# A change to a kernel

A Trainium2 kernel in raw Bass. Each change is traced through the code before it is run; then its result is given, and at the end why.

## The inputs

The reference program's inputs, by name, type and shape:

~~~text
dense_ctx: float32 [512, 16]
ids: int32 [512, 26]
tbl_0: float32 [12500, 32]
tbl_1: float32 [12500, 32]
tbl_2: float32 [1000, 32]
tbl_3: float32 [125000, 32]
tbl_4: float32 [12500, 32]
tbl_5: float32 [125000, 32]
tbl_6: float32 [1000, 32]
tbl_7: float32 [1000, 32]
tbl_8: float32 [12500, 32]
tbl_9: float32 [1000, 32]
tbl_10: float32 [1250, 32]
tbl_11: float32 [12500, 32]
tbl_12: float32 [125000, 32]
tbl_13: float32 [125000, 32]
tbl_14: float32 [1250, 32]
tbl_15: float32 [125000, 32]
tbl_16: float32 [1000, 32]
tbl_17: float32 [12500, 32]
tbl_18: float32 [1250, 32]
tbl_19: float32 [125000, 32]
tbl_20: float32 [12500, 32]
tbl_21: float32 [1250, 32]
tbl_22: float32 [125000, 32]
tbl_23: float32 [1250, 32]
tbl_24: float32 [1250, 32]
tbl_25: float32 [1250, 32]
W_top1: float32 [272, 512]
b_top1: float32 [512]
W_top2: float32 [512, 256]
b_top2: float32 [256]
W_top3: float32 [256, 1]
L0_rec_W1: float32 [128, 26, 26]
L0_rec_b1: float32 [128]
L0_rec_W2: float32 [128, 128, 26]
L0_rec_b2: float32 [128]
~~~

## The kernel

This version passes the check below.

~~~python
from contextlib import ExitStack
import concourse.bass as bass
from concourse import mybir
F32 = mybir.dt.float32
I32 = mybir.dt.int32
ALU = mybir.AluOpType
ACT = mybir.ActivationFunctionType
P = 128
EMB = 32
FIELDS = 26
HALF = FIELDS // 2
SHIFTS = HALF // 2 + 1
WRAP = SHIFTS - 1
HPAIR = HALF * SHIFTS
PAIRS = 2 * HPAIR + 1
C1 = PAIRS - P
C, D = (0, 5), (5, 6)
JLOW = 11
def inside(group, first):
    f0, size = group
    rows = []
    for d in range(size):
        rows.append((first, f0, d, size - d))
        first += size - d
    return rows
PC = inside(C, HPAIR)
PD = inside(D, PC[-1][0] + 1)
PONE = PD[-1][0] + 1
PCD = PONE + 1
PE_ = [PCD + C[1] * D[1], PCD + C[1] * D[1] + JLOW + 1]
assert PONE == P - 1 and PE_[1] + HALF == PAIRS
ONE = FIELDS
JW = FIELDS + 1
J1 = JW - JLOW
H = 128
BATCH = 512
TILES = BATCH // P
QUADS = 4
GROUPS = P // QUADS
GSTEP = 4
STEPS = GROUPS // GSTEP
NSTEP = GSTEP * QUADS
COL_A = P + 64
COL_B = COL_A + HALF
PCOLS = COL_B + HALF + WRAP
M1 = 64 + HALF
GRAM = J1 // 2
GSLOTS = 4
BANDS = [(64, 0, 4, 0), (96, 4, 4, 0), (0, 8, 3, 1), (32, 11, 2, 1)]
K1 = 96 + HALF
PARTS = [(0, 13, COL_A), (13, 20, COL_B), (20, 26, COL_B + 7)]
WARM = 24
D_CTX = 16
N_TOP1 = 512
N_TOP2 = 256
MT1 = N_TOP1 // P
MT2 = N_TOP2 // P
def dlrm_tower(nc, dense_ctx, ids, tables, W_top1, b_top1, W_top2, b_top2, W_top3, W1, b1, W2, b2, out):
    with ExitStack() as ctx:
        def sb(name, shape, dt=F32):
            return ctx.enter_context(nc.sbuf_tensor(name, shape, dt))
        def sem(name):
            return ctx.enter_context(nc.semaphore(name))
        w1 = sb("w1", [P, FIELDS, FIELDS])
        w2 = sb("w2", [P, H, FIELDS])
        wt1 = sb("wt1", [P, 2, N_TOP1])
        wt1c = sb("wt1c", [D_CTX, N_TOP1])
        wt2 = sb("wt2", [P, MT1, N_TOP2])
        vec = sb("vec", [10, P])
        dctx = sb("dctx", [P, TILES, D_CTX])
        ident = sb("ident", [P, P])
        ones = sb("ones", [P, P])
        vecT = sb("vecT", [P, 10])
        b2x32 = sb("b2x32", [P, 1])
        dctxT = sb("dctxT", [D_CTX, BATCH])
        w2t = sb("w2t", [P, FIELDS, H])
        w1ab = sb("w1ab", [P, HALF, HALF])
        w1s = sb("w1s", [P, PAIRS])
        ct = [sb(f"ct{s}", [P, HALF, HALF, HALF]) for s in range(2)]
        folded = sb("folded", [P, FIELDS, PAIRS])
        v0 = sb("v0", [P, FIELDS, H])
        v1 = sb("v1", [P, GRAM, H])
        w1sT0 = sb("w1sT0", [P, H])
        w1c = sb("w1c", [P, GSLOTS, H])
        idx = [sb(f"idx{i}", [P, FIELDS], I32) for i in range(2)]
        rows = sb("rows", [P, FIELDS, EMB])
        prod = sb("prod", [P, GROUPS, PCOLS])
        diag = sb("diag", [P, GROUPS, JW, QUADS])
        t0 = sb("t0", [P, JW, P])
        t1 = sb("t1", [P, GRAM + GSLOTS, P])
        z = [sb(f"z{i}", [P, P]) for i in range(2)]
        h1 = sb("h1", [P, MT1, P])
        h2 = sb("h2", [P, MT2, P])
        y = sb("y", [1, BATCH])
        bank = [ctx.enter_context(nc.psum_tensor(f"bank{i}", [P, 512], F32)) for i in range(8)]
        MOM = [(bank[0], bank[1]), (bank[2], bank[3])]
        Z1, Z2, L1, L2 = bank[4], bank[5], bank[6], bank[7]
        SETUP_BANKS = 6
        s_w1, s_w2, s_vec, s_ctx, s_wt = (sem(n) for n in ("s_w1", "s_w2", "s_vec", "s_ctx", "s_wt"))
        s_idx = [sem(f"s_idx{i}") for i in range(2)]
        s_got = [sem(f"s_got{i}") for i in range(3)]
        s_ident = sem("s_ident")
        s_pad = sem("s_pad")
        s_dv = sem("s_dv")
        s_w1s = sem("s_w1s")
        s_cross = sem("s_cross")
        s_su = sem("s_su")
        s_sf = sem("s_sf")
        s_turn = [sem(f"s_turn{i}") for i in range(3)]
        s_dup = sem("s_dup")
        s_diag = sem("s_diag")
        s_pa = sem("s_pa")
        s_pb = sem("s_pb")
        s_mom = sem("s_mom")
        s_e1 = sem("s_e1")
        s_e0 = sem("s_e0")
        s_eg = sem("s_eg")
        s_z = sem("s_z")
        s_zs = sem("s_zs")
        s_l1 = sem("s_l1")
        s_h1 = sem("s_h1")
        s_l2 = sem("s_l2")
        s_h2 = sem("s_h2")
        s_l3 = sem("s_l3")
        s_y = sem("s_y")
        s_out = sem("s_out")
        s_go = sem("s_go")
        setup = [("vec", 0, 1)]
        setup += [("w2t", j, min(4, FIELDS - j)) for j in range(0, FIELDS, 4)]
        setup += [("fold", j, 2) for j in range(0, FIELDS, 2)]
        setup += [("ctA", x, min(3, HALF - x)) for x in range(0, HALF, 3)]
        setup += [("ctB", x, min(3, HALF - x)) for x in range(0, HALF, 3)]
        setup += [("ctx", 0, TILES)]
        setup += [("wabT", b, n) for _, b, n, _ in BANDS]
        setup += [("w1sT", 0, 2)]
        setup += [("v0", j, min(4, FIELDS - j)) for j in range(HALF, FIELDS, 4)]
        setup += [("v1", x, min(4, J1 - 1 - x)) for x in range(0, J1 - 1, 4)]
        setup += [("v0", j, min(4, HALF - j)) for j in range(0, HALF, 4)]
        where = {}
        for q, (kind, first, n) in enumerate(setup):
            where[kind, first] = q + 1
        done = {kind: where[kind, first] for kind, first, n in setup}
        block = ctx.enter_context(nc.Block())
        @block.sync
        def _(sp):
            ids_v = ids.rearrange("(t p) f -> t p f", p=P)
            for i in range(2):
                sp.dma_start(idx[i][:], ids_v[i]).then_inc(s_idx[i], 16)
            sp.dma_start(w1[:], W1).then_inc(s_w1, 16)
            sp.dma_start(w2[:, 0:H // 2, :], W2[:, 0:H // 2, :]).then_inc(s_w2, 16)
            sp.dma_start(wt1[:], W_top1[0:2 * H, :].rearrange("(c p) n -> p c n", p=P)).then_inc(s_wt, 16)
            sp.dma_start(wt1c[:], W_top1[2 * H:2 * H + D_CTX, :]).then_inc(s_wt, 16)
            sp.dma_start(wt2[:], W_top2.rearrange("(c p) n -> p c n", p=P)).then_inc(s_wt, 16)
            for i in range(2):
                for part, (f0, f1, _) in enumerate(PARTS):
                    sp.wait_ge(s_got[part], 16 * (f1 - f0) * (i + 1))
                sp.dma_start(idx[i][:], ids_v[2 + i]).then_inc(s_idx[i], 16)
            sp.wait_ge(s_y, TILES)
            sp.dma_start(out.rearrange("(o b) c -> o (b c)", o=1), y[:]).then_inc(s_out, 16)
            sp.wait_ge(s_out, 16)
        @block.gpsimd
        def _(pool):
            nc.gpsimd.memset(ones[:], 1.0).then_inc(s_ident, 1)
            pool.wait_ge(s_ident, 1)
            nc.gpsimd.affine_select(out=ident[:], in_=ones[:], compare_op=ALU.is_equal, fill=0.0, base=0,
                                    pattern=[[-1, P]], channel_multiplier=1).then_inc(s_ident, 1)
            with nc.gpsimd.Fori(0, TILES // 2) as u:
                for i in range(2):
                    pool.wait_ge(s_idx[i], u * 16 + 16)
                    for part, (f0, f1, _) in enumerate(PARTS):
                        pool.wait_ge(s_turn[part], u * 2 + i + 1)
                        pool.sem_inc(s_go, 1)
                        for f in range(f0, f1):
                            pool.indirect_dma_start(
                                rows[:, f, :], None, tables[f],
                                bass.IndirectOffsetOnAxis(ap=idx[i][:, f:f + 1], axis=0)).then_inc(s_got[part], 16)
        @block.tensor
        def _(pe):
            pe.sem_inc(s_mom, STEPS)
            pe.sem_inc(s_z, 1)
            pe.wait_ge(s_ident, 2)
            for _ in range(WARM):
                nc.tensor.matmul(L2[:, 0:P], ident[:], ident[:], start=True, stop=True)
            for q, (kind, x0, n) in enumerate(setup):
                ps = bank[q % SETUP_BANKS]
                if q >= SETUP_BANKS:
                    pe.wait_ge(s_sf, q - SETUP_BANKS + 1)
                if kind == "vec":
                    pe.wait_ge(s_vec, 80)
                    mm = nc.tensor.transpose(ps[:, 0:10], vec[:], ident[0:10, 0:10])
                elif kind == "ctx":
                    pe.wait_ge(s_ctx, 16)
                    for i in range(n):
                        mm = nc.tensor.transpose(ps[0:D_CTX, i * P:(i + 1) * P], dctx[:, i, :], ident[:])
                elif kind == "w2t":
                    if x0 == 0:
                        pe.wait_ge(s_w2, 32)
                    for i in range(n):
                        mm = nc.tensor.transpose(ps[:, i * H:(i + 1) * H], w2[:, :, x0 + i], ident[:])
                elif kind == "fold":
                    if x0 == 0:
                        pe.wait_ge(s_w1s, 2)
                        pe.wait_ge(s_sf, done["w2t"])
                    for i in range(n):
                        mm = nc.tensor.matmul(ps[:, i * PAIRS:(i + 1) * PAIRS], w2t[:, x0 + i, :], w1s[:],
                                              start=True, stop=True)
                elif kind in ("ctA", "ctB"):
                    lo = 0 if kind == "ctA" else HALF
                    rhs = w1ab[:] if kind == "ctA" else w1ab[:].rearrange("h b a -> h a b")
                    for i in range(n):
                        mm = nc.tensor.matmul(ps[:, i * HALF * HALF:(i + 1) * HALF * HALF], w2t[:, lo + x0 + i, :], rhs,
                                              start=True, stop=True)
                elif kind == "wabT":
                    for i in range(n):
                        mm = nc.tensor.transpose(ps[0:HALF, i * H:(i + 1) * H], w1ab[:, x0 + i, :], ident[:])
                elif kind == "w1sT":
                    nc.tensor.transpose(ps[:, 0:H], w1s[:, 0:P], ident[:])
                    mm = nc.tensor.transpose(ps[0:C1, H:2 * H], w1s[:, P:PAIRS], ident[:])
                elif kind == "v0":
                    pe.wait_ge(s_cross, 2 if x0 >= HALF else 3)
                    for i in range(n):
                        mm = nc.tensor.transpose(ps[:, i * H:(i + 1) * H], folded[:, x0 + i, 0:P], ident[:])
                elif kind == "v1":
                    for i in range(n):
                        mm = nc.tensor.transpose(ps[0:C1, i * H:(i + 1) * H], folded[:, JLOW + x0 + i, P:PAIRS], ident[:])
                mm.then_inc(s_su, 1)
            pe.wait_ge(s_sf, len(setup))
            pe.wait_ge(s_pad, 1)
            pe.wait_ge(s_wt, 48)
            def moments(t):
                pe.wait_ge(s_diag, t * 12 + 12)
                pe.wait_ge(s_pa, t + 1)
                for s in range(STEPS):
                    m0, m1 = MOM[s % 2]
                    pe.wait_ge(s_pb, t * STEPS + s + 1)
                    if s >= 2:
                        pe.wait_ge(s_e0, t * STEPS + s - 1)
                        pe.wait_ge(s_eg, t * STEPS + s - 1)
                    for g in range(GSTEP):
                        G = s * GSTEP + g
                        mov = diag[:, G, :, :].rearrange("p j r -> p (j r)")
                        nc.tensor.matmul(m0[:, g * P:g * P + JW * QUADS], prod[:, G, 0:P], mov, start=True, stop=True)
                        mm = nc.tensor.matmul(m1[0:M1, g * J1 * QUADS:(g + 1) * J1 * QUADS], prod[:, G, P:P + M1],
                                              mov[:, JLOW * QUADS:], start=True, stop=True)
                    mm.then_inc(s_mom, 1)
            def z2_first(t):
                pe.wait_ge(s_e0, t * STEPS + STEPS)
                for j in range(FIELDS):
                    nc.tensor.matmul(Z2[:, 0:P], v0[:, j, :], t0[:, j, :], start=j == 0, stop=False)
            def z2_rest_z1(t):
                for x in range(GRAM):
                    k = slice(0, C1 if x == GRAM - 1 else 64 + C1)
                    nc.tensor.matmul(Z2[:, 0:P], v1[k, x, :], t1[k, x, :], start=False, stop=x == GRAM - 1)
                nc.tensor.matmul(Z1[:, 0:P], w1sT0[:], t0[:, ONE, :], start=True, stop=False)
                pe.wait_ge(s_eg, t * STEPS + STEPS)
                for x in range(GSLOTS):
                    mm = nc.tensor.matmul(Z1[:, 0:P], w1c[0:K1, x, :], t1[0:K1, GRAM + x, :], start=False,
                                          stop=x == GSLOTS - 1)
                mm.then_inc(s_z, 1)
            def mlp1(t):
                for m in range(MT1):
                    cols = slice(m * P, (m + 1) * P)
                    if m == 0:
                        pe.wait_ge(s_zs, t * 2 + 2)
                    nc.tensor.matmul(L1[:, cols], wt1c[:, cols], dctxT[:, bass.ds(t * P, P)], start=True, stop=False)
                    nc.tensor.matmul(L1[:, cols], wt1[:, 0, cols], z[0][:], start=False, stop=False)
                    mm = nc.tensor.matmul(L1[:, cols], wt1[:, 1, cols], z[1][:], start=False, stop=True)
                mm.then_inc(s_l1, 1)
            def mlp2(t):
                for m in range(MT2):
                    cols = slice(m * P, (m + 1) * P)
                    for c in range(MT1):
                        if m == 0:
                            pe.wait_ge(s_h1, t * MT1 + c + 1)
                        mm = nc.tensor.matmul(L2[:, cols], wt2[:, c, cols], h1[:, c, :], start=c == 0, stop=c == MT1 - 1)
                mm.then_inc(s_l2, 1)
            def mlp3(t):
                pe.wait_ge(s_h2, t * MT2 + MT2)
                for c in range(MT2):
                    mm = nc.tensor.matmul(L1[0:1, 0:P], vecT[:, 8 + c:9 + c], h2[:, c, :], start=c == 0, stop=c == MT2 - 1)
                mm.then_inc(s_l3, 1)
            moments(0)
            z2_first(0)
            z2_rest_z1(0)
            with nc.tensor.Fori(1, TILES) as t:
                moments(t)
                mlp1(t - 1)
                z2_first(t)
                mlp2(t - 1)
                z2_rest_z1(t)
                mlp3(t - 1)
            mlp1(TILES - 1)
            mlp2(TILES - 1)
            mlp3(TILES - 1)
        @block.scalar
        def _(act):
            act.dma_start(w2[:, H // 2:H, :], W2[:, H // 2:H, :]).then_inc(s_w2, 16)
            act.dma_start(vec[0:1, :], b1.rearrange("(o n) -> o n", o=1)).then_inc(s_vec, 16)
            act.dma_start(vec[1:2, :], b2.rearrange("(o n) -> o n", o=1)).then_inc(s_vec, 16)
            act.dma_start(vec[2:6, :], b_top1.rearrange("(o n) -> o n", n=P)).then_inc(s_vec, 16)
            act.dma_start(vec[6:8, :], b_top2.rearrange("(o n) -> o n", n=P)).then_inc(s_vec, 16)
            act.dma_start(vec[8:10, :], W_top3.rearrange("(o n) c -> o (n c)", n=P)).then_inc(s_vec, 16)
            act.dma_start(dctx[:], dense_ctx.rearrange("(t p) c -> p t c", p=P)).then_inc(s_ctx, 16)
            for q, (kind, x0, n) in enumerate(setup):
                ps = bank[q % SETUP_BANKS]
                act.wait_ge(s_su, q + 1)
                if kind == "vec":
                    ins = nc.scalar.copy(vecT[:], ps[:, 0:10])
                elif kind == "ctx":
                    ins = nc.scalar.copy(dctxT[:].rearrange("c (t g r) -> c t r g", t=TILES, r=QUADS),
                                         ps[0:D_CTX, 0:BATCH].rearrange("c (t r g) -> c t r g", t=TILES, r=QUADS))
                elif kind == "w2t":
                    ins = nc.scalar.copy(w2t[:, x0:x0 + n, :], ps[:, 0:n * H].rearrange("p (j h) -> p j h", h=H))
                elif kind == "fold":
                    ins = nc.scalar.copy(folded[:, x0:x0 + n, :],
                                         ps[:, 0:n * PAIRS].rearrange("p (j q) -> p j q", q=PAIRS))
                elif kind in ("ctA", "ctB"):
                    ins = nc.scalar.copy(ct[kind == "ctB"][:, x0:x0 + n, :, :].rearrange("p x b a -> p (x b a)"),
                                         ps[:, 0:n * HALF * HALF])
                elif kind == "wabT":
                    if x0 == 0:
                        act.wait_ge(s_pad, 1)
                    band, slot = next((band, slot) for band, b, _, slot in BANDS if b == x0)
                    ins = nc.scalar.copy(w1c[band:band + HALF, slot:slot + n, :],
                                         ps[0:HALF, 0:n * H].rearrange("p (j h) -> p j h", h=H))
                elif kind == "w1sT":
                    nc.scalar.copy(w1sT0[:], ps[:, 0:H])
                    ins = nc.scalar.copy(w1c[0:C1, 0, :], ps[0:C1, H:2 * H])
                elif kind == "v0":
                    ins = nc.scalar.copy(v0[:, x0:x0 + n, :], ps[:, 0:n * H].rearrange("p (j h) -> p j h", h=H))
                elif kind == "v1":
                    if x0 == 0:
                        act.wait_ge(s_pad, 1)
                    src = ps[0:C1, 0:n * H].rearrange("p (j h) -> p j h", h=H)
                    slot = x0 // 2
                    nc.scalar.copy(v1[0:C1, slot:slot + (n + 1) // 2, :], src[:, 0:n:2, :])
                    ins = nc.scalar.copy(v1[64:64 + C1, slot:slot + n // 2, :], src[:, 1:n:2, :])
                ins.then_inc(s_sf, 1)
            def fill_diag(t):
                act.wait_ge(s_mom, t * STEPS + STEPS)
                for part, (f0, f1, col) in enumerate(PARTS):
                    act.wait_ge(s_turn[part], t + 2)
                    for r in range(QUADS):
                        q = slice(32 * r, 32 * r + 32)
                        nc.scalar.copy(diag[q, :, f0:f1, r], prod[q, :, col:col + f1 - f0]).then_inc(s_diag, 1)
            def copy_moments(t):
                for s in range(STEPS):
                    m0, m1 = MOM[s % 2]
                    n = slice(s * NSTEP, (s + 1) * NSTEP)
                    act.wait_ge(s_mom, t * STEPS + STEPS + s + 1)
                    if s == 0:
                        act.wait_ge(s_z, t + 1)
                    def view(m, p, js, width):
                        return m[0:p, 0:GSTEP * width].rearrange("p (g j r) -> p j g r", g=GSTEP, r=QUADS)[:, js]
                    def dst(x, p0, p, js):
                        return x[p0:p0 + p, js, n].rearrange("p j (g r) -> p j g r", r=QUADS)
                    w = J1 * QUADS
                    nc.scalar.copy(dst(t1, 0, C1, slice(0, GRAM)), view(m1, C1, slice(0, J1, 2), w))
                    nc.scalar.copy(dst(t1, 64, C1, slice(0, GRAM - 1)), view(m1, C1, slice(1, J1 - 1, 2), w))
                    nc.scalar.copy(dst(t1, 0, C1, slice(GRAM, GRAM + 1)),
                                   view(m1, C1, slice(J1 - 1, J1), w)).then_inc(s_e1, 1)
                    nc.scalar.copy(dst(t0, 0, P, slice(0, JW)), view(m0, P, slice(0, JW), P)).then_inc(s_e0, 1)
            def copy_z(t):
                act.wait_ge(s_z, t + 2)
                nc.scalar.copy(z[0][:], Z1[:, 0:P]).then_inc(s_zs, 1)
                nc.scalar.activation(z[1][:], Z2[:, 0:P], ACT.Identity, bias=b2x32[:, 0:1]).then_inc(s_zs, 1)
            def relu1(t):
                act.wait_ge(s_l1, t + 1)
                for m in range(MT1):
                    nc.scalar.activation(h1[:, m, :], L1[:, m * P:(m + 1) * P], ACT.Relu,
                                         bias=vecT[:, 2 + m:3 + m]).then_inc(s_h1, 1)
            def relu2(t):
                act.wait_ge(s_l2, t + 1)
                for m in range(MT2):
                    nc.scalar.activation(h2[:, m, :], L2[:, m * P:(m + 1) * P], ACT.Relu,
                                         bias=vecT[:, 6 + m:7 + m]).then_inc(s_h2, 1)
            def copy_y(t):
                act.wait_ge(s_l3, t + 1)
                nc.scalar.copy(y[0:1, bass.ds(t * P, P)].rearrange("p (r g) -> p r g", r=QUADS),
                               L1[0:1, 0:P].rearrange("p (g r) -> p r g", r=QUADS)).then_inc(s_y, 1)
            fill_diag(0)
            copy_moments(0)
            fill_diag(1)
            copy_z(0)
            with nc.scalar.Fori(1, TILES - 1) as t:
                copy_moments(t)
                relu1(t - 1)
                fill_diag(t + 1)
                relu2(t - 1)
                copy_y(t - 1)
                copy_z(t)
            copy_moments(TILES - 1)
            relu1(TILES - 2)
            relu2(TILES - 2)
            copy_y(TILES - 2)
            copy_z(TILES - 1)
            relu1(TILES - 1)
            relu2(TILES - 1)
            copy_y(TILES - 1)
        @block.vector
        def _(dve):
            chain = [0]
            def link(ins):
                chain[0] += 1
                ins.then_inc(s_dv, 1)
            def linked():
                dve.wait_ge(s_dv, chain[0])
            for part in range(3):
                dve.sem_inc(s_turn[part], 1)
            dve.wait_ge(s_w1, 16)
            nc.vector.tensor_tensor(w1ab[:], w1[:, 0:HALF, HALF:FIELDS].rearrange("h a b -> h b a"),
                                    w1[:, HALF:FIELDS, 0:HALF], ALU.add).then_inc(s_w1s, 1)
            w1f = w1[:].rearrange("h i l -> h (i l)")
            step = FIELDS + 1
            def diagonal(i, l, n):
                a = i * FIELDS + l
                return w1f[:, a:a + (n - 1) * step + 1:step]
            for d in range(SHIFTS):
                c, k, o = d * HALF, HALF - d, HALF
                if d == 0:
                    nc.vector.tensor_copy(w1s[:, c:c + HALF], diagonal(o, o, HALF))
                    continue
                nc.vector.tensor_tensor(w1s[:, c:c + k], diagonal(o, o + d, k), diagonal(o + d, o, k), ALU.add)
                nc.vector.tensor_tensor(w1s[:, c + k:c + HALF], diagonal(o + k, o, d), diagonal(o, o + k, d), ALU.add)
            for c, o, d, n in PC + PD:
                if d == 0:
                    nc.vector.tensor_copy(w1s[:, c:c + n], diagonal(o, o, n))
                else:
                    nc.vector.tensor_tensor(w1s[:, c:c + n], diagonal(o, o + d, n), diagonal(o + d, o, n), ALU.add)
            nc.vector.tensor_tensor(w1s[:, PCD:PE_[0]].rearrange("h (c d) -> h c d", d=D[1]), w1[:, 0:D[0], D[0]:JLOW],
                                    w1[:, D[0]:JLOW, 0:D[0]].rearrange("h d c -> h c d"), ALU.add)
            for x, c in zip((JLOW, JLOW + 1), PE_):
                nc.vector.tensor_tensor(w1s[:, c:c + x], w1[:, x, 0:x], w1[:, 0:x, x], ALU.add)
                nc.vector.tensor_copy(w1s[:, c + x:c + x + 1], w1[:, x, x:x + 1])
            dve.wait_ge(s_sf, where["vec", 0])
            nc.vector.tensor_scalar(b2x32[:], vecT[:, 1:2], float(EMB), None, ALU.mult)
            nc.vector.tensor_copy(w1s[:, PONE:PONE + 1], vecT[:, 0:1]).then_inc(s_w1s, 1)
            link(nc.vector.memset(w1c[:], 0.0))
            link(nc.vector.memset(v1[32:64, :, :], 0.0))
            link(nc.vector.memset(prod[:, :, PAIRS:COL_A], 0.0))
            link(nc.vector.memset(prod[:, :, PONE], 1.0))
            link(nc.vector.memset(diag[:], 0.0))
            link(nc.vector.memset(t1[:, GRAM:GRAM + GSLOTS, :], 0.0))
            link(nc.vector.memset(t1[32:64, 0:GRAM, :], 0.0))
            linked()
            for r in range(QUADS):
                ins = nc.vector.memset(diag[32 * r:32 * r + 32, :, ONE, r], 1.0)
            ins.then_inc(s_pad, 1)
            def fields_in(t, part):
                f0, f1, col = PARTS[part]
                dve.wait_ge(s_got[part], (t + 1) * (16 * (f1 - f0)))
                nc.vector.transpose(prod[:, :, col:col + f1 - f0].rearrange("p g f -> p f g"),
                                    rows[:, f0:f1, :]).then_inc(s_turn[part], 1)
            def half_a(t):
                dve.wait_ge(s_mom, t * STEPS + STEPS)
                fields_in(t, 0)
                dve.wait_ge(s_turn[0], t + 2)
                products_a(nc.vector, prod).then_inc(s_pa, 1)
            def half_b(t):
                fields_in(t, 1)
                dve.wait_ge(s_turn[1], t + 2)
                nc.vector.tensor_copy(prod[:, :, COL_B + HALF:COL_B + HALF + WRAP],
                                      prod[:, :, COL_B:COL_B + WRAP]).then_inc(s_dup, 1)
                fields_in(t, 2)
            def steps(t):
                dve.wait_ge(s_turn[2], t + 2)
                dve.wait_ge(s_dup, t + 1)
                for s in range(STEPS + 2):
                    if s < STEPS:
                        products_b(nc.vector, prod, s * GSTEP, GSTEP).then_inc(s_pb, 1)
                    if s >= 2:
                        m1 = MOM[s % 2][1]
                        dve.wait_ge(s_mom, t * STEPS + STEPS + s - 1)
                        dve.wait_ge(s_e1, t * STEPS + s - 1)
                        if s == 2:
                            dve.wait_ge(s_z, t + 1)
                        n = slice((s - 2) * NSTEP, (s - 1) * NSTEP)
                        for p0, b, nb, slot in BANDS:
                            ins = nc.vector.tensor_copy(
                                t1[p0:p0 + HALF, GRAM + slot:GRAM + slot + nb, n].rearrange("p j (g r) -> p j g r", r=QUADS),
                                m1[64:64 + HALF, 0:GSTEP * J1 * QUADS].rearrange(
                                    "p (g j r) -> p j g r", g=GSTEP, r=QUADS)[:, HALF - JLOW + b:HALF - JLOW + b + nb])
                        ins.then_inc(s_eg, 1)
            def add_all(terms):
                for second in range(2):
                    for dest, *term in terms:
                        if term[second] is not None:
                            ins = nc.vector.tensor_tensor(dest, dest, term[second], ALU.add)
                    if not second:
                        link(ins)
                        linked()
                ins.then_inc(s_cross, 1)
            half_a(0)
            dve.wait_ge(s_sf, where["fold", HALF - 1])
            add_all(low_terms(folded))
            dve.wait_ge(s_sf, done["ctA"])
            add_all(cross_a(folded, ct[0]))
            half_b(0)
            dve.wait_ge(s_sf, done["ctB"])
            add_all(cross_b(folded, ct[1]))
            steps(0)
            with nc.vector.Fori(1, TILES) as t:
                half_a(t)
                half_b(t)
                steps(t)
def with_dims(ap, *dims):
    return bass.AP(tensor=ap.tensor, offset=ap.offset, ap=[list(ap.ap[0])] + [list(d) for d in dims])
def weight(folded, j, pair, *dims):
    return with_dims(folded[:, j, pair:pair + 1], *[(dj * PAIRS + dp, n) for dj, dp, n in dims])
def low_terms(folded):
    terms = []
    nd = D[1]
    for col, o, d, n in PC:
        terms.append((weight(folded, D[0], col, (1, 0, nd), (0, 1, n)),
                      weight(folded, o + d, PCD + o * nd, (0, 1, nd), (1, nd, n)),
                      weight(folded, o, PCD + (o + d) * nd, (0, 1, nd), (1, nd, n)) if d else None))
    for col, o, d, n in PD:
        terms.append((weight(folded, 0, col, (1, 0, C[1]), (0, 1, n)),
                      weight(folded, o + d, PCD, (0, nd, C[1]), (1, 1, n)),
                      weight(folded, o, PCD + d, (0, nd, C[1]), (1, 1, n)) if d else None))
    e_src = (0, PE_[1] - PE_[0], 2)
    e_dst = (1, 0, 2)
    for col, o, d, n in PC + PD:
        terms.append((weight(folded, JLOW, col, e_dst, (0, 1, n)),
                      weight(folded, o + d, PE_[0] + o, e_src, (1, 1, n)),
                      weight(folded, o, PE_[0] + o + d, e_src, (1, 1, n)) if d else None))
    terms.append((weight(folded, JLOW, PCD, e_dst, (0, nd, C[1]), (0, 1, nd)),
                  weight(folded, D[0], PE_[0], e_src, (0, 1, C[1]), (1, 0, nd)),
                  weight(folded, 0, PE_[0] + D[0], e_src, (1, 0, C[1]), (0, 1, nd))))
    terms.append((weight(folded, JLOW, PE_[0], e_dst, (0, 1, JLOW)),
                  weight(folded, 0, PE_[0] + JLOW, e_src, (1, 0, JLOW)), None))
    terms.append((weight(folded, JLOW + 1, PE_[1], (0, 1, JLOW)),
                  weight(folded, 0, PE_[1] + JLOW + 1, (1, 0, JLOW)), None))
    return terms
def crossed(ct, x, a, *dims):
    return with_dims(ct[:, x, 0, a:a + 1], (HALF, HALF), *[(dx * HALF * HALF + da, n) for dx, da, n in dims])
def cross_a(folded, ct):
    def dest(col, *dims):
        return weight(folded, HALF, col, (1, 0, HALF), *dims)
    terms = []
    for col, o, d, n in PC + PD:
        terms.append((dest(col, (0, 1, n)), crossed(ct, o + d, o, (1, 1, n)),
                      crossed(ct, o, o + d, (1, 1, n)) if d else None))
    terms.append((dest(PCD, (0, D[1], C[1]), (0, 1, D[1])),
                  crossed(ct, D[0], 0, (0, 1, C[1]), (1, 0, D[1])),
                  crossed(ct, 0, D[0], (1, 0, C[1]), (0, 1, D[1]))))
    for x, col in zip((JLOW, JLOW + 1), PE_):
        terms.append((dest(col, (0, 1, x + 1)), crossed(ct, x, 0, (0, 1, x + 1)), None))
        terms.append((dest(col, (0, 1, x)), None, crossed(ct, 0, x, (1, 0, x))))
    return terms
def cross_b(folded, ct):
    terms = []
    for d in range(SHIFTS):
        for i, n, up in ((0, HALF - d, d), (HALF - d, d, d - HALF)):
            if n:
                terms.append((weight(folded, 0, d * HALF + i, (1, 0, HALF), (0, 1, n)),
                              crossed(ct, i + up, i, (1, 1, n)), crossed(ct, i, i + up, (1, 1, n)) if d else None))
    return terms
def products_a(eng, prod):
    def field(f, n=1):
        return prod[:, :, COL_A + f:COL_A + f + n]
    for col, o, d, n in PC + PD:
        eng.tensor_tensor(prod[:, :, col:col + n], field(o, n), field(o + d, n), ALU.mult)
    start = field(0)
    eng.tensor_tensor(prod[:, :, PCD:PE_[0]].rearrange("p g (c d) -> p g c d", d=D[1]),
                      with_dims(start, (PCOLS, GROUPS), (1, C[1]), (0, D[1])),
                      with_dims(field(D[0]), (PCOLS, GROUPS), (0, C[1]), (1, D[1])), ALU.mult)
    for x, col in zip((JLOW, JLOW + 1), PE_):
        ins = eng.tensor_tensor(prod[:, :, col:col + x + 1], field(0, x + 1),
                                with_dims(field(x), (PCOLS, GROUPS), (0, x + 1)), ALU.mult)
    return ins
def products_b(eng, prod, g0, groups):
    dst = prod[:, g0:g0 + groups, 0:HPAIR].rearrange("p g (d i) -> p g d i", i=HALF)
    start = prod[:, g0:g0 + groups, COL_B:COL_B + HALF]
    left = with_dims(start, (PCOLS, groups), (0, SHIFTS), (1, HALF))
    right = with_dims(start, (PCOLS, groups), (1, SHIFTS), (1, HALF))
    return eng.tensor_tensor(dst, left, right, ALU.mult)
NAMES = (["dense_ctx", "ids"] + [f"tbl_{i}" for i in range(FIELDS)]
         + ["W_top1", "b_top1", "W_top2", "b_top2", "W_top3", "L0_rec_W1", "L0_rec_b1", "L0_rec_W2", "L0_rec_b2"])
def kernel(**inputs):
    import numpy as _np
    import concourse.bacc as _bacc
    from concourse import mybir as _mybir
    from concourse.bass_utils import run_bass_kernel_spmd as _run
    nc = _bacc.Bacc("TRN2", target_bir_lowering=False, num_devices=1)
    arrays, aps = {}, {}
    for name in NAMES:
        a = _np.ascontiguousarray(inputs[name])
        arrays[f"in_{name}_dram"] = a
        aps[name] = nc.dram_tensor(f"in_{name}_dram", a.shape, _mybir.dt.from_np(a.dtype), kind="ExternalInput").ap()
    out = nc.dram_tensor("out_0_dram", (BATCH, 1), _mybir.dt.float32, kind="ExternalOutput").ap()
    dlrm_tower(nc, aps["dense_ctx"], aps["ids"], [aps[f"tbl_{i}"] for i in range(FIELDS)],
               aps["W_top1"], aps["b_top1"], aps["W_top2"], aps["b_top2"], aps["W_top3"],
               aps["L0_rec_W1"], aps["L0_rec_b1"], aps["L0_rec_W2"], aps["L0_rec_b2"], out)
    r = _run(nc, [arrays], core_ids=[0])
    return r.results[0]["out_0_dram"]
~~~

## The check

Each version is built for the chip and then run in the instruction-level simulator with its race detector on. The run must end, and the outputs must be finite and agree with the reference within bounds. A version can fail by a data race, a semaphore race, a deadlock, NaN or inf, wrong values, a read of memory that it has not written, or a refusal by the build. The simulator fills memory that was never written with NaN and refuses most reads of bytes that still belong to an earlier tile.

## Change 1, to the kernel above

~~~diff
--- before.py
+++ after.py
@@ -48,7 +48,7 @@
 GSLOTS = 4
 BANDS = [(64, 0, 4, 0), (96, 4, 4, 0), (0, 8, 3, 1), (32, 11, 2, 1)]
 K1 = 96 + HALF
-PARTS = [(0, 13, COL_A), (13, 20, COL_B), (20, 26, COL_B + 7)]
+PARTS = [(0, 13, COL_A), (13, 23, COL_B), (23, 26, COL_B + 10)]
 WARM = 24
 D_CTX = 16
 N_TOP1 = 512
@@ -94,8 +94,10 @@
         y = sb("y", [1, BATCH])
         bank = [ctx.enter_context(nc.psum_tensor(f"bank{i}", [P, 512], F32)) for i in range(8)]
         MOM = [(bank[0], bank[1]), (bank[2], bank[3])]
-        Z1, Z2, L1, L2 = bank[4], bank[5], bank[6], bank[7]
-        SETUP_BANKS = 6
+        Z1, Z2 = bank[4], bank[5]
+        L1 = bank[0:4]
+        L2 = bank[6:8]
+        L3 = Z1
         s_w1, s_w2, s_vec, s_ctx, s_wt = (sem(n) for n in ("s_w1", "s_w2", "s_vec", "s_ctx", "s_wt"))
         s_idx = [sem(f"s_idx{i}") for i in range(2)]
         s_got = [sem(f"s_got{i}") for i in range(3)]
@@ -134,12 +136,18 @@
         setup += [("wabT", b, n) for _, b, n, _ in BANDS]
         setup += [("w1sT", 0, 2)]
         setup += [("v0", j, min(4, FIELDS - j)) for j in range(HALF, FIELDS, 4)]
+        before = len(setup)
         setup += [("v1", x, min(4, J1 - 1 - x)) for x in range(0, J1 - 1, 4)]
         setup += [("v0", j, min(4, HALF - j)) for j in range(0, HALF, 4)]
         where = {}
         for q, (kind, first, n) in enumerate(setup):
             where[kind, first] = q + 1
         done = {kind: where[kind, first] for kind, first, n in setup}
+        ring = where["w1sT", 0]
+        setup_bank = [q % 6 for q in range(ring)] + [4, 5, 6, 7] + [6 + q % 2 for q in range(len(setup) - before)]
+        assert len(setup_bank) == len(setup)
+        def freed(q):
+            return max([p + 1 for p in range(q) if setup_bank[p] == setup_bank[q]], default=0)
         block = ctx.enter_context(nc.Block())
         @block.sync
         def _(sp):
@@ -155,7 +163,7 @@
                 for part, (f0, f1, _) in enumerate(PARTS):
                     sp.wait_ge(s_got[part], 16 * (f1 - f0) * (i + 1))
                 sp.dma_start(idx[i][:], ids_v[2 + i]).then_inc(s_idx[i], 16)
-            sp.wait_ge(s_y, TILES)
+            sp.wait_ge(s_y, 1 + TILES)
             sp.dma_start(out.rearrange("(o b) c -> o (b c)", o=1), y[:]).then_inc(s_out, 16)
             sp.wait_ge(s_out, 16)
         @block.gpsimd
@@ -177,14 +185,16 @@
         @block.tensor
         def _(pe):
             pe.sem_inc(s_mom, STEPS)
-            pe.sem_inc(s_z, 1)
+            pe.sem_inc(s_z, 2)
+            pe.sem_inc(s_y, 1)
             pe.wait_ge(s_ident, 2)
             for _ in range(WARM):
-                nc.tensor.matmul(L2[:, 0:P], ident[:], ident[:], start=True, stop=True)
-            for q, (kind, x0, n) in enumerate(setup):
-                ps = bank[q % SETUP_BANKS]
-                if q >= SETUP_BANKS:
-                    pe.wait_ge(s_sf, q - SETUP_BANKS + 1)
+                nc.tensor.matmul(bank[7][:, 0:P], ident[:], ident[:], start=True, stop=True)
+            def make(q):
+                kind, x0, n = setup[q]
+                ps = bank[setup_bank[q]]
+                if freed(q):
+                    pe.wait_ge(s_sf, freed(q))
                 if kind == "vec":
                     pe.wait_ge(s_vec, 80)
                     mm = nc.tensor.transpose(ps[:, 0:10], vec[:], ident[0:10, 0:10])
@@ -217,16 +227,14 @@
                     nc.tensor.transpose(ps[:, 0:H], w1s[:, 0:P], ident[:])
                     mm = nc.tensor.transpose(ps[0:C1, H:2 * H], w1s[:, P:PAIRS], ident[:])
                 elif kind == "v0":
-                    pe.wait_ge(s_cross, 2 if x0 >= HALF else 3)
+                    if x0 in (0, HALF):
+                        pe.wait_ge(s_cross, 2 if x0 else 3)
                     for i in range(n):
                         mm = nc.tensor.transpose(ps[:, i * H:(i + 1) * H], folded[:, x0 + i, 0:P], ident[:])
                 elif kind == "v1":
                     for i in range(n):
                         mm = nc.tensor.transpose(ps[0:C1, i * H:(i + 1) * H], folded[:, JLOW + x0 + i, P:PAIRS], ident[:])
                 mm.then_inc(s_su, 1)
-            pe.wait_ge(s_sf, len(setup))
-            pe.wait_ge(s_pad, 1)
-            pe.wait_ge(s_wt, 48)
             def moments(t):
                 pe.wait_ge(s_diag, t * 12 + 12)
                 pe.wait_ge(s_pa, t + 1)
@@ -243,55 +251,71 @@
                         mm = nc.tensor.matmul(m1[0:M1, g * J1 * QUADS:(g + 1) * J1 * QUADS], prod[:, G, P:P + M1],
                                               mov[:, JLOW * QUADS:], start=True, stop=True)
                     mm.then_inc(s_mom, 1)
-            def z2_first(t):
+            def z2_b(t):
                 pe.wait_ge(s_e0, t * STEPS + STEPS)
-                for j in range(FIELDS):
-                    nc.tensor.matmul(Z2[:, 0:P], v0[:, j, :], t0[:, j, :], start=j == 0, stop=False)
-            def z2_rest_z1(t):
+                for j in range(HALF, FIELDS):
+                    nc.tensor.matmul(Z2[:, 0:P], v0[:, j, :], t0[:, j, :], start=j == HALF, stop=False)
+            def z2_second_chunk():
                 for x in range(GRAM):
                     k = slice(0, C1 if x == GRAM - 1 else 64 + C1)
-                    nc.tensor.matmul(Z2[:, 0:P], v1[k, x, :], t1[k, x, :], start=False, stop=x == GRAM - 1)
+                    nc.tensor.matmul(Z2[:, 0:P], v1[k, x, :], t1[k, x, :], start=False, stop=False)
+            def z1(t):
+                pe.wait_ge(s_y, t + 1)
                 nc.tensor.matmul(Z1[:, 0:P], w1sT0[:], t0[:, ONE, :], start=True, stop=False)
                 pe.wait_ge(s_eg, t * STEPS + STEPS)
                 for x in range(GSLOTS):
                     mm = nc.tensor.matmul(Z1[:, 0:P], w1c[0:K1, x, :], t1[0:K1, GRAM + x, :], start=False,
                                           stop=x == GSLOTS - 1)
                 mm.then_inc(s_z, 1)
-            def mlp1(t):
+            def z2_a():
+                for j in range(HALF):
+                    mm = nc.tensor.matmul(Z2[:, 0:P], v0[:, j, :], t0[:, j, :], start=False, stop=j == HALF - 1)
+                mm.then_inc(s_z, 1)
+            def mlp(t):
+                def chunk(m):
+                    return slice(m * P, (m + 1) * P)
                 for m in range(MT1):
-                    cols = slice(m * P, (m + 1) * P)
-                    if m == 0:
-                        pe.wait_ge(s_zs, t * 2 + 2)
-                    nc.tensor.matmul(L1[:, cols], wt1c[:, cols], dctxT[:, bass.ds(t * P, P)], start=True, stop=False)
-                    nc.tensor.matmul(L1[:, cols], wt1[:, 0, cols], z[0][:], start=False, stop=False)
-                    mm = nc.tensor.matmul(L1[:, cols], wt1[:, 1, cols], z[1][:], start=False, stop=True)
-                mm.then_inc(s_l1, 1)
-            def mlp2(t):
-                for m in range(MT2):
-                    cols = slice(m * P, (m + 1) * P)
-                    for c in range(MT1):
-                        if m == 0:
-                            pe.wait_ge(s_h1, t * MT1 + c + 1)
-                        mm = nc.tensor.matmul(L2[:, cols], wt2[:, c, cols], h1[:, c, :], start=c == 0, stop=c == MT1 - 1)
-                mm.then_inc(s_l2, 1)
-            def mlp3(t):
-                pe.wait_ge(s_h2, t * MT2 + MT2)
+                    nc.tensor.matmul(L1[m][:, 0:P], wt1c[:, chunk(m)], dctxT[:, bass.ds(t * P, P)], start=True, stop=False)
+                for c in range(2):
+                    pe.wait_ge(s_zs, t * 2 + c + 1)
+                    for m in range(MT1):
+                        mm = nc.tensor.matmul(L1[m][:, 0:P], wt1[:, c, chunk(m)], z[c][:], start=False, stop=c == 1)
+                        if c == 1:
+                            mm.then_inc(s_l1, 1)
+                for c in range(MT1):
+                    pe.wait_ge(s_h1, t * MT1 + c + 1)
+                    for m in range(MT2):
+                        mm = nc.tensor.matmul(L2[m][:, 0:P], wt2[:, c, chunk(m)], h1[:, c, :], start=c == 0,
+                                              stop=c == MT1 - 1)
+                        if c == MT1 - 1:
+                            mm.then_inc(s_l2, 1)
                 for c in range(MT2):
-                    mm = nc.tensor.matmul(L1[0:1, 0:P], vecT[:, 8 + c:9 + c], h2[:, c, :], start=c == 0, stop=c == MT2 - 1)
+                    pe.wait_ge(s_h2, t * MT2 + c + 1)
+                    mm = nc.tensor.matmul(L3[0:1, 0:P], vecT[:, 8 + c:9 + c], h2[:, c, :], start=c == 0, stop=c == MT2 - 1)
                 mm.then_inc(s_l3, 1)
+            for q in range(before):
+                make(q)
+            pe.wait_ge(s_sf, ring)
+            pe.wait_ge(s_pad, 1)
             moments(0)
-            z2_first(0)
-            z2_rest_z1(0)
+            for q in range(before, done["v1"]):
+                make(q)
+            z2_b(0)
+            z1(0)
+            for q in range(done["v1"], len(setup)):
+                make(q)
+            z2_second_chunk()
+            pe.wait_ge(s_sf, len(setup))
+            z2_a()
+            pe.wait_ge(s_wt, 48)
+            mlp(0)
             with nc.tensor.Fori(1, TILES) as t:
                 moments(t)
-                mlp1(t - 1)
-                z2_first(t)
-                mlp2(t - 1)
-                z2_rest_z1(t)
-                mlp3(t - 1)
-            mlp1(TILES - 1)
-            mlp2(TILES - 1)
-            mlp3(TILES - 1)
+                z2_b(t)
+                z1(t)
+                z2_second_chunk()
+                z2_a()
+                mlp(t)
         @block.scalar
         def _(act):
             act.dma_start(w2[:, H // 2:H, :], W2[:, H // 2:H, :]).then_inc(s_w2, 16)
@@ -301,8 +325,9 @@
             act.dma_start(vec[6:8, :], b_top2.rearrange("(o n) -> o n", n=P)).then_inc(s_vec, 16)
             act.dma_start(vec[8:10, :], W_top3.rearrange("(o n) c -> o (n c)", n=P)).then_inc(s_vec, 16)
             act.dma_start(dctx[:], dense_ctx.rearrange("(t p) c -> p t c", p=P)).then_inc(s_ctx, 16)
-            for q, (kind, x0, n) in enumerate(setup):
-                ps = bank[q % SETUP_BANKS]
+            def take(q):
+                kind, x0, n = setup[q]
+                ps = bank[setup_bank[q]]
                 act.wait_ge(s_su, q + 1)
                 if kind == "vec":
                     ins = nc.scalar.copy(vecT[:], ps[:, 0:10])
@@ -336,9 +361,10 @@
                     nc.scalar.copy(v1[0:C1, slot:slot + (n + 1) // 2, :], src[:, 0:n:2, :])
                     ins = nc.scalar.copy(v1[64:64 + C1, slot:slot + n // 2, :], src[:, 1:n:2, :])
                 ins.then_inc(s_sf, 1)
-            def fill_diag(t):
+            def fill_diag(t, parts):
                 act.wait_ge(s_mom, t * STEPS + STEPS)
-                for part, (f0, f1, col) in enumerate(PARTS):
+                for part in parts:
+                    f0, f1, col = PARTS[part]
                     act.wait_ge(s_turn[part], t + 2)
                     for r in range(QUADS):
                         q = slice(32 * r, 32 * r + 32)
@@ -349,7 +375,7 @@
                     n = slice(s * NSTEP, (s + 1) * NSTEP)
                     act.wait_ge(s_mom, t * STEPS + STEPS + s + 1)
                     if s == 0:
-                        act.wait_ge(s_z, t + 1)
+                        act.wait_ge(s_z, t * 2 + 2)
                     def view(m, p, js, width):
                         return m[0:p, 0:GSTEP * width].rearrange("p (g j r) -> p j g r", g=GSTEP, r=QUADS)[:, js]
                     def dst(x, p0, p, js):
@@ -360,43 +386,42 @@
                     nc.scalar.copy(dst(t1, 0, C1, slice(GRAM, GRAM + 1)),
                                    view(m1, C1, slice(J1 - 1, J1), w)).then_inc(s_e1, 1)
                     nc.scalar.copy(dst(t0, 0, P, slice(0, JW)), view(m0, P, slice(0, JW), P)).then_inc(s_e0, 1)
-            def copy_z(t):
-                act.wait_ge(s_z, t + 2)
+            def mlp(t):
+                act.wait_ge(s_z, t * 2 + 3)
                 nc.scalar.copy(z[0][:], Z1[:, 0:P]).then_inc(s_zs, 1)
+                act.wait_ge(s_z, t * 2 + 4)
                 nc.scalar.activation(z[1][:], Z2[:, 0:P], ACT.Identity, bias=b2x32[:, 0:1]).then_inc(s_zs, 1)
-            def relu1(t):
-                act.wait_ge(s_l1, t + 1)
                 for m in range(MT1):
-                    nc.scalar.activation(h1[:, m, :], L1[:, m * P:(m + 1) * P], ACT.Relu,
-                                         bias=vecT[:, 2 + m:3 + m]).then_inc(s_h1, 1)
-            def relu2(t):
-                act.wait_ge(s_l2, t + 1)
+                    act.wait_ge(s_l1, t * MT1 + m + 1)
+                    nc.scalar.activation(h1[:, m, :], L1[m][:, 0:P], ACT.Relu, bias=vecT[:, 2 + m:3 + m]).then_inc(s_h1, 1)
                 for m in range(MT2):
-                    nc.scalar.activation(h2[:, m, :], L2[:, m * P:(m + 1) * P], ACT.Relu,
-                                         bias=vecT[:, 6 + m:7 + m]).then_inc(s_h2, 1)
-            def copy_y(t):
+                    act.wait_ge(s_l2, t * MT2 + m + 1)
+                    nc.scalar.activation(h2[:, m, :], L2[m][:, 0:P], ACT.Relu, bias=vecT[:, 6 + m:7 + m]).then_inc(s_h2, 1)
                 act.wait_ge(s_l3, t + 1)
                 nc.scalar.copy(y[0:1, bass.ds(t * P, P)].rearrange("p (r g) -> p r g", r=QUADS),
-                               L1[0:1, 0:P].rearrange("p (g r) -> p r g", r=QUADS)).then_inc(s_y, 1)
-            fill_diag(0)
+                               L3[0:1, 0:P].rearrange("p (g r) -> p r g", r=QUADS)).then_inc(s_y, 1)
+            for q in range(done["fold"]):
+                take(q)
+            act.wait_ge(s_pad, 1)
+            fill_diag(0, [0])
+            for q in range(done["fold"], ring):
+                take(q)
+            fill_diag(0, [1, 2])
+            for q in range(ring, before):
+                take(q)
             copy_moments(0)
-            fill_diag(1)
-            copy_z(0)
+            for q in range(before, len(setup)):
+                take(q)
+            fill_diag(1, [0])
+            mlp(0)
             with nc.scalar.Fori(1, TILES - 1) as t:
+                fill_diag(t, [1, 2])
                 copy_moments(t)
-                relu1(t - 1)
-                fill_diag(t + 1)
-                relu2(t - 1)
-                copy_y(t - 1)
-                copy_z(t)
+                fill_diag(t + 1, [0])
+                mlp(t)
+            fill_diag(TILES - 1, [1, 2])
             copy_moments(TILES - 1)
-            relu1(TILES - 2)
-            relu2(TILES - 2)
-            copy_y(TILES - 2)
-            copy_z(TILES - 1)
-            relu1(TILES - 1)
-            relu2(TILES - 1)
-            copy_y(TILES - 1)
+            mlp(TILES - 1)
         @block.vector
         def _(dve):
             chain = [0]
@@ -462,18 +487,20 @@
                 nc.vector.tensor_copy(prod[:, :, COL_B + HALF:COL_B + HALF + WRAP],
                                       prod[:, :, COL_B:COL_B + WRAP]).then_inc(s_dup, 1)
                 fields_in(t, 2)
-            def steps(t):
+            def steps(t, between=()):
                 dve.wait_ge(s_turn[2], t + 2)
                 dve.wait_ge(s_dup, t + 1)
                 for s in range(STEPS + 2):
                     if s < STEPS:
                         products_b(nc.vector, prod, s * GSTEP, GSTEP).then_inc(s_pb, 1)
+                    if between and 2 <= s < STEPS:
+                        add(*between[s - 2])
                     if s >= 2:
                         m1 = MOM[s % 2][1]
                         dve.wait_ge(s_mom, t * STEPS + STEPS + s - 1)
                         dve.wait_ge(s_e1, t * STEPS + s - 1)
                         if s == 2:
-                            dve.wait_ge(s_z, t + 1)
+                            dve.wait_ge(s_z, t * 2 + 2)
                         n = slice((s - 2) * NSTEP, (s - 1) * NSTEP)
                         for p0, b, nb, slot in BANDS:
                             ins = nc.vector.tensor_copy(
@@ -481,24 +508,31 @@
                                 m1[64:64 + HALF, 0:GSTEP * J1 * QUADS].rearrange(
                                     "p (g j r) -> p j g r", g=GSTEP, r=QUADS)[:, HALF - JLOW + b:HALF - JLOW + b + nb])
                         ins.then_inc(s_eg, 1)
-            def add_all(terms):
-                for second in range(2):
-                    for dest, *term in terms:
-                        if term[second] is not None:
-                            ins = nc.vector.tensor_tensor(dest, dest, term[second], ALU.add)
-                    if not second:
-                        link(ins)
-                        linked()
-                ins.then_inc(s_cross, 1)
+            def add(terms, second):
+                if second:
+                    linked()
+                for dest, *term in terms:
+                    if term[second] is not None:
+                        ins = nc.vector.tensor_tensor(dest, dest, term[second], ALU.add)
+                link(ins)
             half_a(0)
             dve.wait_ge(s_sf, where["fold", HALF - 1])
-            add_all(low_terms(folded))
+            low = low_terms(folded)
+            add(low, 0)
+            add(low, 1)
+            dve.sem_inc(s_cross, 1)
             dve.wait_ge(s_sf, done["ctA"])
-            add_all(cross_a(folded, ct[0]))
+            cross = cross_a(folded, ct[0])
+            add(cross, 0)
+            add(cross, 1)
+            dve.sem_inc(s_cross, 1)
             half_b(0)
+            cross = cross_b(folded, ct[1])
             dve.wait_ge(s_sf, done["ctB"])
-            add_all(cross_b(folded, ct[1]))
-            steps(0)
+            third = -(-len(cross) // 3)
+            parts = [(cross[x * third:(x + 1) * third], second) for second in range(2) for x in range(3)]
+            steps(0, parts)
+            dve.sem_inc(s_cross, 1)
             with nc.vector.Fori(1, TILES) as t:
                 half_a(t)
                 half_b(t)
~~~

### Trace

1. The diff, in order:
- `PARTS` becomes 0-13, 13-23, 23-26, touching `rows`, `prod`, `s_got`, `s_turn`.
- `L1` becomes banks 0-3, `L2` banks 6-7, `L3` is `Z1` (bank 4).
- `setup_bank` and `freed` replace `q % SETUP_BANKS`.
- The final `s_y` wait becomes 1 + TILES; PE pre-increments `s_z` by 2 and `s_y` by 1.
- The PE setup becomes `make(q)`, split around `moments(0)`; Z2 is split into `z2_b`, `z2_second_chunk`, `z2_a`; the MLP is one function.
- ACT gets `take(q)`, `fill_diag(t, parts)` and `mlp(t)`.
- DVE's `add_all` becomes `add`, with `dve.sem_inc(s_cross, 1)`; `cross_b` is spread over `steps(0)`.

2. `PARTS`. Part 1 fills COL_B to COL_B+10 and part 2 COL_B+10 to COL_B+13. The wrap copy reads COL_B to COL_B+6, all in part 1, after `dve.wait_ge(s_turn[1], t + 2)`. The `s_got` waits use `f1 - f0` on every engine. This closes.

3. Setup counts: vec 1, w2t 7, fold 13, ctA 5, ctB 5, ctx 1, wabT 4, w1sT 1 give `ring` = 37. Four high v0 entries give `before` = 41, then v1 4 and low v0 4: 49 in all. `setup_bank` has 37 + 4 + 8 = 49, so the assertion holds. Entries 37-40 use banks 4, 5, 6, 7; 41-48 alternate 6, 7. `freed(37)` = 35, `freed(38)` = 36, `freed(39)` = 0 since bank 6 is new, `freed(41)` = 40, `freed(48)` = 47. Bank 7's warm-up matmuls belong to PE itself, and no other engine reads them.

4. Could `moments(0)` overwrite setup banks? It uses banks 0-3, and `pe.wait_ge(s_sf, ring)` shows all 37 entries taken. Before `z2_b(0)` writes bank 5, `make(42)` has waited for `s_sf` 41, so entries 37-40 are copied and v0[13..25] is written. `z2_second_chunk` reads v1 from entries 41-44, which need `s_sf` 45; `make(48)` has waited for 47. `z2_a` follows the wait for 49. The transposes between Z2's pieces use banks 6 and 7, so Z2's accumulation in bank 5 is not cleared.

5. Loop semaphores. `s_z` starts at 2, then gains one from `z1` and one from `z2_a`. `copy_moments(0)` needs 2, ACT's `mlp(0)` needs 3 and 4, `copy_moments(1)` needs 4, and the last tile needs 9 and 10. PE's two matmul increments come in order: the Trainium skill's tensor-engine page says that matmuls complete in program order. `s_y` starts at 1; `z1(1)` needs 2, the first output copy, which protects `L3` in bank 4; SP needs 5. PE's first wait for 1 follows its own increment, and ACT cannot increment earlier because `s_l3` comes later.

6. Bank reuse by the MLP. Banks 0-3 are written after PE has waited for all `s_e0` and `s_eg` of the tile. Banks 6-7 follow `s_sf` 49 and later all `s_h2`. Bank 4 is overwritten by `L3` after both `s_zs`. The next `moments` comes after all four `s_h1`. Two accumulation groups open in one bank do not occur, since each L1 and L2 chunk has its own bank.

7. Deadlock? ACT fills part 0 after entry fold, waiting for `half_a(0)`, which needs only DMA, the `s_mom` pre-increment and the vec take. `fill_diag(0, [1, 2])` needs `half_b(0)`, which needs ctA, already taken. `take(37)` needs `s_cross` 2, raised before `half_b(0)`. `make(45)` needs `s_cross` 3 after `steps(0)`, whose steps need ACT's `copy_moments(0)`, before any take past 41. For tiles 1-3, part 0 is filled ahead and parts 1, 2 just before `copy_moments`; 12 increments per tile match `s_diag`. No cycle appears.

8. `cross_b` has 1 + 6*2 = 13 terms; `third` = 5, so the slices are 5, 5 and 3, over two passes: six parts at s = 2..7. The first of the second passes waits `linked()`, so each second add follows all firsts. Is v1's early transpose short of an addition? `cross_b` writes j 0-12, columns below 91, while v1 reads columns from 128: no overlap.

9. Who orders `folded` for PE now? Before, the last addition itself carried `ins.then_inc(s_cross, 1)`. Now `add` ends with `link(ins)`, which raises `s_dv`, and then `dve.sem_inc(s_cross, 1)` stands alone, with no `linked()` between. The PSUM page of the Trainium skill says that sequencer-only semaphore operations wait only for earlier instructions to be dispatched, and that a trailing increment is not a completion signal.

10. Does another wait close it? For the first increment: `add(cross, 1)` begins with `linked()`, so the low terms have completed before the second increment. For the second: PE's `make(37)` waits for `s_cross` 2 and `freed(37)` = 35, an ACT count. ACT's earlier `fill_diag(0, [0])` depends on `half_a(0)`, before the additions. Nothing waits on the `s_dv` value of `add(cross, 1)`.

11. The bytes. That pass has four PC terms, five PD terms, PCD and two PE terms: 12 instructions. PC and PD write `folded[:, 13..25]` in columns 91-126; the last three write from column 128. `make(37)` to `make(40)` transpose `folded[:, 13..25, 0:P]`, columns 0-127. The VectorE queue is 8 deep by the Trainium skill, so several PD additions may still be queued or running when the sequencer raises `s_cross`. The PE read and DVE write therefore meet on PD columns, with no ordering.

12. The third increment is less exposed. The last addition is at s = 7, and many copies with waits follow; `z1(0)` also waits for `s_eg` 8 from later DVE instructions on a strict FIFO queue. v1's reads come after `s_pb` from s = 6, issued after a `linked()` that covers `cross_a`.

13. Weighing: banks, counts and the start-up order hold. The exposed place is the second `dve.sem_inc(s_cross, 1)`, which replaces a completion increment and lets PE read `folded` while VectorE still adds to it. The forecast is a data race on `folded`, reported before any output comparison; the remaining doubt is whether the simulator lets this increment follow the engine's completion.

Verdict before the run: it fails with a data race (chance of passing: 27 in 100).

### Result

The version failed with a data race.

~~~text
RaceCondition: Single-core race (core 0)
READ(folded) without proper synchronization with prior op WRITE(folded) which is DVE instruction #117, but this READ is only synchronized with DVE instructions through #116.
Prior Instruction I-1390 : DVE TensorTensor wait:S[s_dv]>=10 out=[dt.float32@folded_set+2475:[[4758, 128], [183, 13], [1, 4]]] in=[dt.float32@folded_set+2475:[[4758, 128], [183, 13], [1, 4]], dt.float32@ct0_set+1:[[2197, 128], [13, 13], [170, 4]]] op=AluOpType.add 
Current Instruction I-428 :  PE Matmult wait:S[s_cross]>=2 out=[dt.float32@bank4_set:[[512, 128], [1, 128]]] in=[dt.float32@ident_set:[[128, 128], [1, 128]], dt.float32@folded_set+2379:[[4758, 128], [1, 128]]] start_tensor_calc=True stop_tensor_calc=True is_transpose=True tile_size=(128, 128) tile_position=(0, 0) 
~~~

## Trying a fix

Step 9 found it, and steps 10 and 11 place it: PE I-428 waits for `s_cross` 2, yet DVE #117, I-1390, is ordered only through #116. Each `dve.sem_inc(s_cross, 1)` must become its last addition's completion increment, the third included.

~~~diff
--- before.py
+++ after.py
@@ -509,5 +509,5 @@
                                     "p (g j r) -> p j g r", g=GSTEP, r=QUADS)[:, HALF - JLOW + b:HALF - JLOW + b + nb])
                         ins.then_inc(s_eg, 1)
-            def add(terms, second):
+            def add(terms, second, last=False):
                 if second:
                     linked()
@@ -515,23 +515,24 @@
                     if term[second] is not None:
                         ins = nc.vector.tensor_tensor(dest, dest, term[second], ALU.add)
-                link(ins)
+                if last:
+                    ins.then_inc(s_cross, 1)
+                else:
+                    link(ins)
             half_a(0)
             dve.wait_ge(s_sf, where["fold", HALF - 1])
             low = low_terms(folded)
             add(low, 0)
-            add(low, 1)
-            dve.sem_inc(s_cross, 1)
+            add(low, 1, True)
             dve.wait_ge(s_sf, done["ctA"])
             cross = cross_a(folded, ct[0])
             add(cross, 0)
-            add(cross, 1)
-            dve.sem_inc(s_cross, 1)
+            add(cross, 1, True)
             half_b(0)
             cross = cross_b(folded, ct[1])
             dve.wait_ge(s_sf, done["ctB"])
             third = -(-len(cross) // 3)
-            parts = [(cross[x * third:(x + 1) * third], second) for second in range(2) for x in range(3)]
+            parts = [(cross[x * third:(x + 1) * third], second, second == 1 and x == 2)
+                     for second in range(2) for x in range(3)]
             steps(0, parts)
-            dve.sem_inc(s_cross, 1)
             with nc.vector.Fori(1, TILES) as t:
                 half_a(t)
~~~

Each `s_cross` increment now comes from the final addition of its set on the in-order VectorE queue, as in the passing kernel, so the transposes follow every addition. Counts stay 1, 2, 3. The marked additions leave the `s_dv` chain, but `chain[0]` skips them too, and first passes stay linked before second ones. The third increment moves to s = 7 and adds no wait. A second race in the rearranged banks or counts, hidden so far, is the remaining risk. Chance of passing: 80 in 100.

The patched version passed the check.

The run confirms that completion increments on the last additions remove the race, with no second failure behind it. It was not run on a chip. The patch cures the fault and gives up nothing of the change; the third increment, never reported, moved as well, and no hunk ran alone. The cause's "Each" and "must become" are too strong. By the code only the second increment left a read unordered, and a `linked()` before that `dve.sem_inc(s_cross, 1)` would also wait for completion; neither smaller patch was run.

## Why change 1 failed

The deciding rule is the one on the PSUM page of the Trainium skill: a sequencer's semaphore operation waits for dispatch of earlier engine instructions, not for their completion. Before the change `add_all` put `ins.then_inc(s_cross, 1)` on the last addition, and on the strict FIFO of VectorE that completion covers the pass. Without it a chip could transpose unfinished sums; how often was not measured.

The trace in hindsight. Step 9 decided it, and step 10 rightly kept the second increment. Step 10's "Nothing waits on the `s_dv` value of `add(cross, 1)`" is false as written: the `linked()` calls in `steps(0)` wait for it, but only after the increment. Step 11 is false in "PC and PD write `folded[:, 13..25]` in columns 91-126": the second pass skips d = 0, so its columns are 96-105 and 112-126. Its "therefore meet on PD columns" is too narrow: the reported pair is a PC term, columns 96-99. The count of 12 instructions holds. Step 13's doubt, that the increment might follow the engine's completion, is settled for the simulator: it does not. The first and third increments, called closed or less exposed in steps 10 and 12, were not reported. By the code both were already ordered: the `linked()` in `add(cross, 1)` covers the low terms before `s_cross` reaches 2, and `z1(0)` waits for `s_eg` 8, whose last copies follow every `cross_b` addition on the VectorE queue, before `make(45)` reads.

To carry over. When a completion increment is moved off the last engine instruction onto a separate `sem_inc`, check that a wait for that instruction or an explicit drain of its engine stands between them, or that the consumer also waits for another completion that implies it, such as that of a later engine instruction on the same in-order queue.
